# A change to a kernel

A Trainium2 kernel in Tile. Each change is traced through the code before it is run; then its result is given, and at the end why.

## The inputs

From the reference program:

~~~python
kernel_name = 'mk_conv_preact_d2_conv_nchw16_601811'
def setup_inputs(seed: int = 0):
    np.random.seed(seed)
    _w = jnp.asarray
    def _rec_inputs():
        import jax
        import jax.numpy as jnp
        _gk = jax.random.key(seed)
        x = -0.0003929 + 0.9999 * jax.random.normal(jax.random.fold_in(_gk, 1), (16, 16, 256, 256), jnp.float32)
        return x
    x = _rec_inputs()
    def _L0_conv_setup():
        import jax, jax.numpy as jnp
        import numpy as np
        K_SIZE = 3
        PAD = K_SIZE // 2
        def _diag_L(n, k):
            half = k // 2
            d = np.zeros(n, dtype=np.float32)
            d[:half] = 1.0
            d[n - half:] = 1.0
            if 2 * half < k:
                d[half] = 1.0
            return d
        def _circular_pad(w, H, W, k, p):
            w = jnp.roll(jnp.pad(jnp.flip(w, -1), ((0, 0), (0, 0), (0, 0), (0, W - k))), -p, axis=-1)
            w = jnp.roll(jnp.pad(jnp.flip(w, -2), ((0, 0), (0, 0), (0, H - k), (0, 0))), -p, axis=-2)
            return w
        key = jax.random.key(seed)
        kx, kw = jax.random.split(key)
        x = jax.random.normal(kx, (16, 16, 256, 256), dtype=jnp.float32)
        weight = jax.random.normal(kw, (16, 16, 3, 3), dtype=jnp.float32) * (2.0 / (16 * 9)) ** 0.5
        return {'x': x, 'weight': weight}
    _L0_conv_all = _L0_conv_setup()
    _L0_conv_in = {k: v for k, v in _L0_conv_all.items() if k in ('weight', )}
    del _L0_conv_all
    def _L1_conv_setup():
        import jax, jax.numpy as jnp
        import numpy as np
        TWO_PI = 2.0 * np.pi
        def _fftfreq(n, d):
            k = (jnp.arange(n) + n // 2) % n - n // 2
            return k.astype(jnp.float32) / (n * d)
        key = jax.random.key(seed)
        ks = jax.random.split(key, 7)
        B, Cin, Cout, Ny, Nx, M1, M2 = (16, 16, 16, 256, 256, 4, 4)
        scale = 1.0 / (Cin * Cout)
        def crand(k, shape):
            kr, ki = jax.random.split(k)
            return (scale * jax.random.uniform(kr, shape) + 1j * scale * jax.random.uniform(ki, shape)).astype(jnp.complex64)
        x = jax.random.normal(ks[0], (B, Cin, Ny, Nx), dtype=jnp.float32)
        ty = jnp.arange(Ny, dtype=jnp.float32).reshape(1, Ny)
        tx = jnp.arange(Nx, dtype=jnp.float32).reshape(1, Nx)
        weights_pole1 = crand(ks[1], (Cin, Cout, M1))
        weights_pole2 = crand(ks[2], (Cin, Cout, M2))
        weights_residue = crand(ks[3], (Cin, Cout, M1, M2))
        return {'x': x, 'ty': ty, 'tx': tx, 'weights_pole1': weights_pole1, 'weights_pole2': weights_pole2, 'weights_residue': weights_residue}
    _L1_conv_all = _L1_conv_setup()
    _L1_conv_in = {k: v for k, v in _L1_conv_all.items() if k in ('ty', 'tx', 'weights_pole1', 'weights_pole2', 'weights_residue', )}
    del _L1_conv_all
    return {
        "x": x,
        "L0_conv_weight": _L0_conv_in["weight"],
        "L1_conv_ty": _L1_conv_in["ty"],
        "L1_conv_tx": _L1_conv_in["tx"],
        "L1_conv_weights_pole1": _L1_conv_in["weights_pole1"],
        "L1_conv_weights_pole2": _L1_conv_in["weights_pole2"],
        "L1_conv_weights_residue": _L1_conv_in["weights_residue"],
    }
~~~

## The kernel

This version passes the check below. Parts that the changes do not touch are left out, as marked.

~~~python
from contextlib import ExitStack
import numpy as np
import concourse.bass as bass
import concourse.tile as tile
from concourse import mybir
from concourse._compat import with_exitstack
FP = mybir.dt.float32
AF = mybir.ActivationFunctionType
ALU = mybir.AluOpType
AX = mybir.AxisListType
PSUM = bass.MemoryType.PSUM
DRAM = bass.MemoryType.DRAM
B = 16
C = 16
N = 256
P = 128
PI = float(np.pi)
@with_exitstack
def conv_then_laplace_kernel(ctx: ExitStack, tc: tile.TileContext, a: dict, out: bass.AP):
    nc = tc.nc
    x = a["x"]
    cp = ctx.enter_context(tc.tile_pool(name="const", bufs=1))
    dp = ctx.enter_context(tc.tile_pool(name="scratch", bufs=1, space=DRAM))
    def const(name, shape, src=None):
        t = cp.tile(shape, FP, name=name, tag=name)
        nc.sync.dma_start(out=t, in_=a[name] if src is None else src)
        return t
# ... lines 28 to 30 left out
    o2 = cp.tile([P, B, 2, 16], FP, name="o2", tag="o2")
    proj = cp.tile([P, 2, B, 16, 2], FP, name="proj", tag="proj")
    jmat = cp.tile([P, 3, P], FP, name="jmat", tag="jmat")
    vD = [dp.tile([2, P, C, N], FP, name=f"vD{b}", tag=f"vD{b}") for b in range(B)]
    aD = dp.tile([P, 2 * C, N * B], FP, name="aD", tag="aD")
    yD = dp.tile([P, 2 * C, 4, 4, 16 * B], FP, name="yD", tag="yD")
    cD = dp.tile([P, 4, 8, N], FP, name="cD", tag="cD")
    hD = dp.tile([7, 2, C * C * 4], FP, name="hD", tag="hD")
    eD = [dp.tile([n, P, C, 2, P], FP, name=f"eD{n}", tag=f"eD{n}") for n in (2, 1)]
    def omega(o, k, d):
        nc.vector.tensor_scalar(o, k, d, 2.0 * PI, ALU.mult, ALU.mult)
    step = cp.tile([P, 2, 2], FP, name="step", tag="step")
    nc.sync.dma_start(out=step[:, 0], in_=a["ty"][:, 0:2].to_broadcast([P, 2]))
    nc.sync.dma_start(out=step[:, 1], in_=a["tx"][:, 0:2].to_broadcast([P, 2]))
    rd = cp.tile([P, 2], FP, name="rd", tag="rd")
    nc.vector.tensor_tensor(rd, step[:, :, 1], step[:, :, 0], ALU.subtract)
    nc.vector.tensor_scalar(rd, rd, float(N), None, ALU.mult)
    nc.vector.reciprocal(rd, rd)
    ptab = ExitStack()
    tp = ptab.enter_context(tc.tile_pool(name="tables", bufs=1))
    vmr = tp.tile([P, 2, B, C], FP, name="vmr", tag="vmr")
    tabE = tp.tile([P, C + 1, P], FP, name="tabE", tag="tabE")
    tabO = tp.tile([P, C + 1, P], FP, name="tabO", tag="tabO")
    hB = tp.tile([P, 2, C, P], FP, name="hB", tag="hB")
    coef = [tp.tile([P, C, 4, 4, 2], FP, name=f"coef{j}", tag=f"coef{j}") for j in range(2)]
# ... lines 56 to 58 left out
    wp = p1.enter_context(tc.tile_pool(name="conv_w", bufs=1))
    xp = p1.enter_context(tc.tile_pool(name="xt", bufs=5))
    vp = p1.enter_context(tc.tile_pool(name="vt", bufs=4))
    fp = p1.enter_context(tc.tile_pool(name="v_sums", bufs=2))
    jp = p1.enter_context(tc.tile_pool(name="junk", bufs=1))
    sp = p1.enter_context(tc.tile_pool(name="stats", bufs=2))
    sw = p1.enter_context(tc.tile_pool(name="setup", bufs=1))
    pc = p1.enter_context(tc.tile_pool(name="p_conv", bufs=6, space=PSUM))
    pst = p1.enter_context(tc.tile_pool(name="p_stat", bufs=1, space=PSUM))
    psu = p1.enter_context(tc.tile_pool(name="p_setup", bufs=1, space=PSUM))
    p1.enter_context(tc.manual_schedule())
    def load_x(b, h):
        t = xp.tile([P, 18, N + 2], FP, name="xt", tag="xt")
        nc.sync.dma_start(out=t, in_=x[b][:, 16 * h : 16 * h + 18])
        return t
    halves = {0: [load_x(0, 0)]}
    def load1(name, shape, pool=wp):
        t = pool.tile(shape, FP, name=name, tag=name)
        nc.sync.dma_start(out=t, in_=a[name])
        return t
    wband = load1("wband", [P, 2, 3, 32], tp)
    imask = load1("imask", [P, 2, 3, 32], tp)
    g128 = load1("g128", [P, P], tp)
    m16 = load1("m16", [P, C], tp)
    halves[0].append(load_x(0, 1))
    halves[1] = [load_x(1, h) for h in range(2)]
    nc.sync.dma_start(out=jmat, in_=a["jmat"])
    ones = tp.tile([P, P], FP, name="ones", tag="ones")
    nc.vector.memset(ones, 1.0)
    wsum = wp.tile([P, 4, 32], FP, name="wsum", tag="wsum")
    def sum_taps():
        nc.vector.tensor_reduce(wsum[:, 0], wband.rearrange("p h t m -> p m (h t)"), AX.X, ALU.add)
        nc.vector.tensor_scalar(wsum[:, 0], wsum[:, 0], 0.25, None, ALU.mult)
        for c in range(1, 4):
            nc.vector.tensor_copy(wsum[:, c], wsum[:, 0])
    def newton(sd, var, tmp):
        nc.vector.reciprocal(tmp, sd)
        nc.vector.tensor_tensor(tmp, tmp, var, ALU.mult)
        nc.vector.tensor_tensor(sd, sd, tmp, ALU.add)
        nc.vector.tensor_scalar(sd, sd, 0.5, None, ALU.mult)
    def x_stats(b):
        st = sp.tile([P, C, 6], FP, name="xst", tag="xst")
        def moments(j):
            r0 = 1 + 2 * (j % 8)
            nc.vector.bn_stats(st[:, j, :], halves[b][j // 8][:, r0 : r0 + 2, 1 : N + 1])
        for j in range(8):
            yield 38 - j, lambda: moments(j)
        for j in range(8, C):
            yield 33 - j // 2, lambda: moments(j)
        q = sp.tile([P, 12], FP, name="xq", tag="xq")
        mean, pvar, mu, d, e, var, sd, tmp, r, nb, bias = (q[:, j : j + 1] for j in range(11))
        yield 24, lambda: nc.vector.bn_aggr(q[:, 0:2], st)
        def spread(lhs, rhs):
            ps = pst.tile([P, 512], FP, name="ps_stat", tag="ps_stat")
            nc.tensor.matmul(ps[:, 0:1], lhsT=lhs, rhs=rhs, start=True, stop=True)
            return ps[:, 0:1]
        ps = []
        yield 18, lambda: ps.append(spread(g128, mean))
        def about_mean():
            nc.vector.tensor_copy(mu, ps[0])
            nc.vector.tensor_tensor(d, mean, mu, ALU.subtract)
            nc.vector.scalar_tensor_tensor(e, d, d, pvar, ALU.mult, ALU.add)
        yield 17, about_mean
        yield 14, lambda: ps.append(spread(g128, e))
        def root():
            nc.vector.tensor_scalar(var, ps[1], 1e-5, None, ALU.add)
            nc.scalar.activation(sd, var, AF.Sqrt)
        yield 12, root
        wc = sp.tile([P, 2, 3, 32], FP, name="wc", tag="wc")
        def conv_weights():
            newton(sd, var, tmp)
            nc.vector.reciprocal(r, sd)
            nc.vector.scalar_tensor_tensor(
                wc.rearrange("p h t m -> p (h t m)"),
                wband.rearrange("p h t m -> p (h t m)"),
                r,
                imask.rearrange("p h t m -> p (h t m)"),
                ALU.mult,
                ALU.add,
            )
            nc.vector.tensor_scalar(nb, mu, r, -1.0, ALU.mult, ALU.mult)
        yield 9, conv_weights
        yield 5, lambda: ps.append(spread(wsum.rearrange("p c m -> p (c m)"), nb))
        def biases():
            nc.vector.tensor_copy(bias, ps[2])
            nc.vector.tensor_scalar(shift[:, b : b + 1], mu, -1.0, None, ALU.mult)
            ready[b] = wc, bias
        yield 3, biases
    vst = tp.tile([P, B, 4, 6], FP, name="vst", tag="vst")
    sums = tp.tile([P, 2, B, 12], FP, name="sums", tag="sums")
    shift = tp.tile([P, B], FP, name="shift", tag="shift")
    def mirror(g, b, u, lo, hi):
        both = fp.tile([P, 2, 2, N], FP, name="vsum", tag="vsum")
        nc.vector.tensor_tensor(both, lo, hi, ALU.add)
        nc.vector.tensor_tensor(lo, lo, hi, ALU.subtract)
        folded.append((g + 3, b, u, (both, lo)))
    def conv(g):
        for c in range(4):
            for r in range(4):
                at = g if r < 2 else g - 3
                if not 0 <= at < 24 * B:
                    continue
                b, u, n = at // 24, at // 6 % 4, at % 6
                phase, tap = n // 3, n % 3
                if n == 0 and c == 0:
                    acc[r] = pc.tile([P, 2, N], FP, name="ps_conv", tag="ps_conv")
                q = 8 * (u % 2) + c + phase + (r < 2)
                rows = slice(32 * r, 32 * r + 32)
                nc.tensor.matmul(
                    acc[r][32 * c : 32 * c + 32],
                    lhsT=ready[b][0][rows, phase, tap],
                    rhs=halves[b][u // 2][rows, q : q + 5 : 4, 2 - tap : 2 - tap + N],
                    start=n == 0,
                    stop=n == 5,
                )
        for r in (0, 1) if g % 6 == 5 else (2, 3) if g % 6 == 2 else ():
            at = g if r < 2 else g - 3
            if not 0 <= at < 24 * B:
                continue
            b, u = at // 24, at // 6 % 4
            if r % 2 == 0:
                vt = vp.tile([P, 2, 2, N], FP, name="vt", tag="vt")
                acc["v", r // 2] = vt
            col = slice(3 * u + r - 1, 3 * u + r)
            by_sums = {"accum_out": sums[:, 0, b, col]} if r else {}
            nc.scalar.activation(vt[:, r % 2], acc[r], AF.Identity, bias=ready[b][1], **by_sums)
            if r == 0:
                later.append((g + 2, lambda b=b, u=u, v=vt[:, 0]: nc.vector.bn_stats(vst[:, b, u], v)))
            if r % 2 == 0:
                continue
            for k in (1,) if r == 1 else (2, 3):
                col = slice(3 * u + k - 1, 3 * u + k)
                junk = jp.tile([P, 2, N], FP, name="junk", tag="junk")
                nc.scalar.activation(
                    junk,
                    vt[:, k % 2],
                    AF.Square,
                    bias=shift[:, b : b + 1],
                    accum_out=sums[:, 1, b, col],
                )
            if r == 3:
                later.append((g + 2, lambda g=g, b=b, u=u, lo=acc["v", 0], hi=vt: mirror(g, b, u, lo, hi)))
        while later and (later[0][0] <= g or g >= 24 * B + 2):
            later.pop(0)[1]()
        if g % 24 == 4 and g >= 24:
            nc.vector.bn_aggr(ms[:, g // 24 - 1], vst[:, g // 24 - 1])
        while folded and (folded[0][0] <= g or g >= 24 * B + 2):
            _, b, u, tiles = folded.pop(0)
            for j, t in enumerate(tiles):
                for r in range(2):
                    y = 64 * r + 16 * u
                    nc.sync.dma_start(
                        out=vD[b][j, y : y + 16].rearrange("(t y) c x -> (y c) t x", t=2),
                        in_=t[:, r],
                    )
    ms = tp.tile([P, B, 2], FP, name="ms", tag="ms")
    vs = tp.tile([P, 6, B], FP, name="vs", tag="vs")
    vrhs = tp.tile([P, 2, B, C], FP, name="vrhs", tag="vrhs")
    def v_stats(b0, b1, bank):
        bs, nb = slice(b0, b1), b1 - b0
        n = 12.0 * 512
        m1, v1 = ms[:, bs, 0], ms[:, bs, 1]
        m2, v2, d, mean, mu, e = (vs[:, j, bs] for j in range(6))
        tt, ts, st = (
            nc.vector.tensor_tensor,
            nc.vector.tensor_scalar,
            nc.vector.scalar_tensor_tensor,
        )
        nc.vector.tensor_reduce(m2, sums[:, 0, bs], AX.X, ALU.add)
        nc.vector.tensor_reduce(v2, sums[:, 1, bs], AX.X, ALU.add)
        ts(m2, m2, 1 / n, None, ALU.mult)
        tt(d, m2, shift[:, bs], ALU.add)
        tt(d, d, d, ALU.mult)
        st(v2, v2, 1 / n, d, ALU.mult, ALU.subtract)
        st(mean, m2, 3.0, m1, ALU.mult, ALU.add)
        ts(mean, mean, 0.25, None, ALU.mult)
        yield
        ps = bank()[:, 0:nb]
        nc.tensor.matmul(ps, lhsT=g128, rhs=mean, start=True, stop=True)
        yield
        nc.vector.tensor_copy(mu, ps)
        for m, v in ((m1, v1), (m2, v2)):
            tt(d, m, mu, ALU.subtract)
            tt(d, d, d, ALU.mult)
            tt(v, v, d, ALU.add)
        st(e, v2, 3.0, v1, ALU.mult, ALU.add)
        ts(e, e, 0.25, None, ALU.mult)
        r = vrhs[:, :, bs]
        shape = [P, nb, C]
        for j, z in enumerate((mean, e)):
            tt(
                r[:, j],
                m16.unsqueeze(1).to_broadcast(shape),
                z.unsqueeze(2).to_broadcast(shape),
                ALU.mult,
            )
        yield
        ps = bank()[:, 0 : 2 * nb * C]
        nc.tensor.matmul(
            ps, lhsT=ones, rhs=r.rearrange("p s b c -> p s (b c)"), start=True, stop=True
        )
        yield
        pm, pv = (
            ps[:, nb * C * j : nb * C * (j + 1)].rearrange("p (b c) -> p b c", b=nb)
            for j in range(2)
        )
        var, sd = r[:, 0], r[:, 1]
        ts(var, pv, 1e-5, None, ALU.add)
        nc.scalar.activation(sd, var, AF.Sqrt)
        ts(vmr[:, 1, bs], pm, -4.0, None, ALU.mult)
        yield
        newton(sd, var, vmr[:, 0, bs])
        nc.vector.reciprocal(vmr[:, 0, bs], sd)
    def make_poles():
        pz = sw.tile([P, 64, 16], FP, name="s_pz", tag="s_pb")
# ... lines 274 to 276 left out
        yield
        tt, st = nc.vector.tensor_tensor, nc.vector.scalar_tensor_tensor
        top = sw.tile([P, 2], FP, name="s_top", tag="s_top")
        nc.vector.tensor_scalar(top, rd, 2.0 * PI * P, None, ALU.mult)
        tt(r2, re, re, ALU.mult)
        tt(t, im, im, ALU.mult)
        tt(m, r2, t, ALU.add)
        tt(sq, r2, t, ALU.subtract)
        st(nb, re, -2.0, im, ALU.mult, ALU.mult)
        for side in range(2):
            e = slice(8 * side, 8 * side + 8)
# ... lines 288 to 290 left out
        nc.vector.reciprocal(qi, qi)
        st(qr, re, -1.0, qi, ALU.mult, ALU.mult)
        tt(qi, qi, t, ALU.mult)
        nc.vector.tensor_scalar(im, im, -1.0, None, ALU.mult)
        yield
        nc.sync.dma_start(
            out=hD.rearrange("c s (p e) -> p (c s) e", e=8),
            in_=pz[:, 0:7].rearrange("p c (s e) -> p (c s) e", e=8),
        )
        yield
        yield
    def make_hat(side):
        hatT = wp.tile([P, 6 * N], FP, name="hatT", tag="hatT")
        hatT = hatT[:, 0 : 2 * N].rearrange("p (j e t) -> p j e t", j=2, e=2)
        nc.sync.dma_start(out=hatT, in_=a[f"hatT{side}"])
        om = sw.tile([P, 3], FP, name="s_kcol", tag="s_kcol")
        nc.sync.dma_start(out=om[:, 0:1], in_=a["kcol"])
        om1, om2, scale = (om[:, j : j + 1] for j in range(3))
        to = ((tabE[:, 1:], tabO[:, :C]), (hB[:, 0], hB[:, 1]))[side]
        n = C * C * 2
        for half in range(2):
            tags = "s_re0", "s_re1", "s_pb", "s_im0", "s_im1", "s_den0", "s_den1"
            tiles = [
                sw.tile([P, 2 * n if t == "s_pb" else n], FP, name=t, tag=t)[:, 0:n] for t in tags
            ]
            pr, npi, m, sq, nb, g, b2 = tiles
            at = slice(half * n, half * n + n)
            for j in range(5):
                nc.sync.dma_start(out=tiles[j], in_=hD[j, side, at].partition_broadcast(P))
            yield
            yield
            if half == 0:
                omega(om1, om1, rd[:, side : side + 1])
                nc.vector.tensor_tensor(om2, om1, om1, ALU.mult)
                nc.vector.tensor_scalar(scale, cols[:, 17:18], -1.0, 1.0, ALU.mult, ALU.add)
                nc.vector.tensor_tensor(scale, scale, om1, ALU.add)
                nc.vector.tensor_scalar(hatT[:, 1], hatT[:, 1], scale, None, ALU.mult)
            yield
            nc.scalar.activation(g, sq, AF.Square, bias=om2)
            nc.scalar.activation(b2, nb, AF.Square)
            yield
            nc.gpsimd.tensor_tensor(g, g, b2, ALU.add)
            yield
            nc.vector.reciprocal(g, g)
            yield
            for z in (pr, npi, nb):
                nc.gpsimd.tensor_tensor(z, z, g, ALU.mult)
            yield
            nc.vector.scalar_tensor_tensor(sq, sq, om2, g, ALU.add, ALU.mult)
            yield
            nc.vector.scalar_tensor_tensor(pr, m, om2, pr, ALU.add, ALU.mult)
            nc.vector.scalar_tensor_tensor(npi, m, om2, npi, ALU.subtract, ALU.mult)
            for j, z in ((5, sq), (6, nb)):
                nc.sync.dma_start(out=z[0:1], in_=hD[j, side, at].unsqueeze(0))
            yield
            yield
            for eo in range(2):
                hv = to[eo].rearrange("p i (m r) -> p i m r", r=2)[:, 8 * half : 8 * half + 8]
                for ri, parts in enumerate(((pr, sq), (npi, nb))):
                    ps = psu.tile([P, 512], FP, name="ps_setup", tag="ps_setup")
                    for j, src in enumerate(parts):
                        nc.tensor.matmul(
                            ps, lhsT=hatT[:, j, eo], rhs=src, start=j == 0, stop=j == 1
                        )
                    yield
                    nc.scalar.copy(hv[:, :, :, ri], ps.rearrange("p (i m) -> p i m", i=8))
                    yield
    def make_coef():
        rs = sw.tile([P, C, 4, 2], FP, name="s_rs", tag="s_th")
        nc.sync.dma_start(out=rs, in_=a["res_kq"])
        yield
        yield
        u = sw.tile([P, 4, C, 4], FP, name="s_u", tag="s_rn")
        m0, m1 = cols[:, 0:1], cols[:, 1:2]
        rr, ri = rs[:, :, :, 0], rs[:, :, :, 1]
        nc.vector.tensor_scalar(u[:, 0], rr, m0, None, ALU.mult)
        nc.vector.tensor_scalar(u[:, 1], ri, m0, None, ALU.mult)
        nc.vector.tensor_scalar(u[:, 2], ri, m1, None, ALU.mult)
        nc.vector.tensor_scalar(u[:, 3], rr, m1, None, ALU.mult)
        nc.vector.tensor_tensor(u[:, 0], u[:, 0], u[:, 2], ALU.subtract)
        nc.vector.tensor_tensor(u[:, 1], u[:, 1], u[:, 3], ALU.add)
        nc.vector.tensor_scalar(u[:, 2], u[:, 1], -1.0, None, ALU.mult)
        for k in range(4):
            mk = cols[:, 12 + k : 13 + k]
            for part, s, src in ((0, 0, 0), (0, 1, 2), (1, 0, 1), (1, 1, 0)):
                nc.vector.tensor_scalar(coef[part][:, :, k, :, s], u[:, src], mk, None, ALU.mult)
        yield
    def make_exps(which):
        pl = sw.tile([P, C, 2], FP, name="s_pl", tag="s_pl")
        nc.sync.dma_start(out=pl, in_=a[f"pole_e{which + 1}"])
        t = sw.tile([P, N], FP, name="s_t", tag="s_t")
        nc.sync.dma_start(out=t, in_=a[("ty", "tx")[which]].to_broadcast([P, N]))
        sign, phase, turns = (cols[:, 2 + 3 * which + j : 3 + 3 * which + j] for j in range(3))
        pim = sw.tile([P, C], FP, name="s_pim", tag="s_pim")
        nc.vector.tensor_scalar(pim, pl[:, :, 1], sign, None, ALU.mult)
        yield
        for q in range(8):
            th = sw.tile([P, 2, N], FP, name="s_th", tag="s_th")
            rn = sw.tile([P, 2, N], FP, name="s_rn", tag="s_rn")
            ex = sw.tile([P, 2, N], FP, name="s_ex", tag=f"s_ex{q % 2}")
            for j in range(2):
                i = 2 * q + j
                nc.gpsimd.tensor_scalar(th[:, j], t, pim[:, i : i + 1], None, ALU.mult)
                nc.scalar.activation(ex[:, j], t, AF.Exp, scale=pl[:, i, 0:1])
            nc.gpsimd.tensor_scalar(rn, th, 1.0 / (2 * PI), turns, ALU.mult, ALU.add)
            magic = 1.5 * 2.0**23
            nc.gpsimd.tensor_scalar(rn, rn, magic, None, ALU.add)
            nc.gpsimd.tensor_scalar(rn, rn, magic, None, ALU.subtract)
            yield
            c1 = 6.28125
            c2 = float(np.float32(1.93500518798828125e-3))
            c3 = 2 * np.pi - c1 - c2
            for c in (c1, c2, c3):
                nc.vector.scalar_tensor_tensor(th, rn, -float(c), th, ALU.mult, ALU.add)
            nc.vector.tensor_scalar(th, th, phase, 3.1415925, ALU.add, ALU.min)
            nc.vector.tensor_scalar(th, th, -3.1415925, None, ALU.max)
            yield
            nc.scalar.activation(th, th, AF.Sin)
            yield
            nc.gpsimd.tensor_tensor(th, th, ex, ALU.mult)
            for op, eo in ((ALU.add, 0), (ALU.subtract, 1)):
                nc.gpsimd.tensor_tensor(
                    ex[:, :, eo * P : eo * P + P], th[:, :, 0:P], th[:, :, N - 1 : P - 1 : -1], op
                )
            yield
            for o in range(2 - which):
                nc.sync.dma_start(
                    out=eD[which][o, :, 2 * q : 2 * q + 2].rearrange("p i e t -> p i (e t)"),
                    in_=ex,
                )
    def make_c():
        space = wp.tile([P, 6 * N], FP, name="s_space", tag="hatT")
        om = space[:, 0:N]
        rk = space[:, N : N + 128].rearrange("p (k q r) -> p k q r", k=C, q=4)
        pk = space[:, N + 128 : N + 160].rearrange("p (k r) -> p k r", k=C)
        t1 = space[:, N + 160 : N + 224].rearrange("p (k q) -> p k q", k=C)
        z = space[:, 2 * N : 2 * N + 64].rearrange("p (j k) -> p j k", j=4)
        rc = space[:, 3 * N : 4 * N].rearrange("p (s k q r) -> p s k q r", s=2, k=C, q=4)
        nc.sync.dma_start(out=pk, in_=a["pole1_ip"])
        nc.sync.dma_start(out=rk, in_=a["res_ip"])
        nc.sync.dma_start(out=om, in_=a["kslot"].to_broadcast([P, N]))
        yield
        yield
        omega(om, om, rd[:, 0:1])
# ... lines 435 to 437 left out
        nc.vector.tensor_scalar(t1, ri, m1, 0.5, ALU.mult, ALU.mult)
        nc.vector.tensor_scalar(rc[:, 0, :, :, 0], rr, m0, 0.5, ALU.mult, ALU.mult)
        nc.vector.tensor_tensor(rc[:, 0, :, :, 0], rc[:, 0, :, :, 0], t1, ALU.subtract)
        nc.vector.tensor_scalar(t1, rr, m1, 0.5, ALU.mult, ALU.mult)
        nc.vector.tensor_scalar(rc[:, 0, :, :, 1], ri, m0, 0.5, ALU.mult, ALU.mult)
        nc.vector.tensor_tensor(rc[:, 0, :, :, 1], rc[:, 0, :, :, 1], t1, ALU.add)
        nc.vector.tensor_copy(rc[:, 1, :, :, 0], rc[:, 0, :, :, 0])
        nc.vector.tensor_scalar(rc[:, 1, :, :, 1], rc[:, 0, :, :, 1], -1.0, None, ALU.mult)
        nm1 = sw.tile([P, 1], FP, name="s_nm1", tag="s_nm1")
        nc.vector.tensor_scalar(nm1, m1, -1.0, None, ALU.mult)
# ... lines 448 to 454 left out
        for k0 in range(0, C, 2):
            at = k0 // 2 % 2
            den = sw.tile([P, 2, N], FP, name="s_cden", tag=f"s_den{at}")
            num = sw.tile([P, 2, N], FP, name="s_num", tag=f"s_re{at}")
            for j in range(2):
                k = k0 + j
                nc.gpsimd.tensor_scalar(den[:, j], om, npi[:, k : k + 1], None, ALU.add)
                nc.gpsimd.tensor_tensor(den[:, j], den[:, j], den[:, j], ALU.mult)
                nc.gpsimd.tensor_scalar(den[:, j], den[:, j], pr2[:, k : k + 1], None, ALU.add)
                nc.gpsimd.tensor_scalar(num[:, j], om, nm1, s0[:, k : k + 1], ALU.mult, ALU.add)
            yield
            nc.vector.reciprocal(den, den)
            w = sw.tile([P, 2, 4, 2, 4, 8], FP, name="s_w", tag=f"s_im{at}")
            for odd in range(2):
                for st in range(2):
                    nc.gpsimd.tensor_tensor(
                        w[:, odd, :, st],
                        kmask.rearrange("p (a b) -> p a b", a=4)
                        .unsqueeze(3)
                        .to_broadcast([P, 4, 4, 8]),
                        rc[:, st, k0 + odd]
                        .rearrange("p a b -> p (a b)")
                        .unsqueeze(1)
# ... lines 478 to 482 left out
            yield
            nc.gpsimd.tensor_tensor(num, num, den, ALU.mult)
            yield
            yield
            c4 = sw.tile([P, 4, N], FP, name="s_c", tag="s_pb")
            for i0 in range(0, 4, 2):
                c = c4[:, i0 : i0 + 2]
                ps = psu.tile([P, 2, N], FP, name="ps_setup", tag="ps_setup")
                for ii in range(2):
                    for odd in range(2):
                        halves_of = num[:, odd].rearrange("p (h n) -> p h n", h=2)
                        for st in range(2):
                            at = 64 * odd + 32 * st
                            nc.tensor.matmul(
                                ps[at : at + 32, ii].rearrange("p (h n) -> p h n", h=2),
                                lhsT=w[:, odd, i0 + ii, st].rearrange("p i m -> p (i m)"),
                                rhs=halves_of[:, ::-1] if st else halves_of,
                                start=True,
                                stop=True,
# ... lines 502 to 510 left out
    def chain(*gens):
        for gen in gens:
            yield from gen
    ready, acc, later, folded = {}, {}, [], []
    for j, (_, piece) in enumerate(x_stats(0)):
        if j == 8:
# ... lines 517 to 519 left out
    for b in range(1, B):
        at_step.setdefault(max(0, 24 * b - 40), []).append((b, x_stats(b)))
    going = []
    tables = (
        (2, 0, chain(make_poles(), make_hat(0), make_hat(1), make_c())),
        (5, 1, chain(make_exps(0), make_exps(1), make_coef())),
    )
    early = v_stats(0, B - 4, lambda: pst.tile([P, 512], FP, name="ps_stat", tag="ps_stat"))
    for g in range(24 * B + 3):
        conv(g)
        if g > 24 * (B - 4) + 8 and g % 3 == 0:
            next(early, None)
        b, n = divmod(g, 24)
        if b + 2 < B and n == 3:
            halves[b + 2] = [load_x(b + 2, 0)]
        if b + 2 < B and n == 15:
            halves[b + 2].append(load_x(b + 2, 1))
        for b, gen in at_step.get(g, ()):
            going.append([b, gen, next(gen)])
        for it in list(going):
            while it[2] is not None and g >= 24 * it[0] - it[2][0]:
                it[2][1]()
                it[2] = next(it[1], None)
# ... lines 543 to 552 left out
    def pool(stage, name, bufs=1, **kw):
        return stage.enter_context(tc.tile_pool(name=name, bufs=bufs, reuse_waits="tile", **kw))
# ... lines 555 to 561 left out
    kp = pool(p1, "b_const")
    pa = pool(p1, "p_y", 3, space=PSUM)
    px = pool(p1, "p_x", 4, space=PSUM)
    pd = pool(p1, "p_d", space=PSUM)
    p1.enter_context(tc.manual_schedule())
    sgn = kp.tile([P, 2], FP, name="sgn", tag="sgn")
# ... lines 568 to 570 left out
    def load_v(i, b0, eng=nc.sync):
        s = sp.tile([P, 2, 4, N], FP, name="s", tag="s")
        for j in range(4):
            eng.dma_start(
                out=s[:, :, j], in_=vD[b0 + j][:, :, i, :].rearrange("h y x -> y h x")
            )
        return s
    def fold(i, b0, s):
        vf = f1.tile([P, 2, 2, 4, P], FP, name="vf", tag="vf")
        lo, hi = s[:, :, :, 0:P], s[:, :, :, N - 1 : P - 1 : -1]
        for j in range(4):
            nc.vector.scalar_tensor_tensor(
                vf[:, 0, 0, j], lo[:, 0, j], vmr[:, 1, b0 + j, i : i + 1], hi[:, 0, j], ALU.add, ALU.add
            )
        nc.vector.tensor_tensor(vf[:, 0, 1], lo[:, 1], hi[:, 1], ALU.add)
        vq = fp.tile([P, 2, 2, 4, 2, 64], FP, name="vq", tag="vq")
        def again(xo, eng):
            lo, hi = vf[:, xo, :, :, 0:64], vf[:, xo, :, :, P - 1 : 63 : -1]
            eng.tensor_tensor(vq[:, xo, :, :, 0], lo, hi, ALU.add)
            eng.tensor_tensor(vq[:, xo, :, :, 1], lo, hi, ALU.subtract)
        again(0, nc.vector)
        nc.vector.tensor_tensor(vf[:, 1], lo, hi, ALU.subtract)
        again(1, nc.gpsimd)
        return vq.rearrange("p e o b h x -> p e o b (h x)")
    def lines(i, b0, vf, t, j):
        for xo in range(2):
            ps = pa.tile([P, 512], FP, name="ps_y", tag="ps_y")
# ... lines 598 to 613 left out
            nc.scalar.activation(
                t[:, xo, j].rearrange("p l n -> p (l n)"),
                ps[:, 0:384],
                AF.Copy,
                scale=vmr[:, 0, b0 + j, i : i + 1],
            )
    def columns(i, b0, t, spec, psd):
# ... lines 621 to 631 left out
        for j in range(0, 4, 2):
            ps = [px.tile([P, 2, 2, P], FP, name="ps_x", tag="ps_x") for _ in range(2)]
            for h in range(2):
                rows = slice(64 * h, 64 * h + 64)
                for xo in range(2):
# ... lines 637 to 643 left out
                    )
            pairs.append((j, *(z.rearrange("p b t f -> p t f b") for z in ps)))
        lo, hi = slice(0, P), slice(P, N)
        st = nc.vector.scalar_tensor_tensor
        qs = []
        for j, even, odd in pairs:
            q = kpp.tile([P, 2, P, 2], FP, name="q", tag="q")
            nc.scalar.copy(q, odd)
            qs.append(q)
        for (j, even, odd), q in zip(pairs, qs):
            bs = slice(b0 + j, b0 + j + 2)
            st(spec[:, 0, lo, bs], q[:, 1], m, even[:, 0], ALU.mult, ALU.add)
            st(spec[:, 1, lo, bs], q[:, 0], m, even[:, 1], ALU.mult, ALU.subtract)
            st(spec[:, 0, hi, bs], even[:, 0], n, q[:, 1], ALU.mult, ALU.add)
            st(spec[:, 1, hi, bs], even[:, 1], n, q[:, 0], ALU.mult, ALU.subtract)
        return pairs, qs
    def first_slots(b0, spec, pairs, qs):
        flat = spec.rearrange("p r f b -> p (r f) b")
        for (j, even, odd), q in zip(pairs, qs):
            bs = slice(b0 + j, b0 + j + 2)
            nc.vector.tensor_copy(flat[:, 0:385:384, bs], even[:, :, 0])
            nc.gpsimd.tensor_tensor(
                flat[:, 256:127:-128, bs],
                q[:, :, 0],
                sgn.unsqueeze(2).to_broadcast([P, 2, 2]),
                ALU.mult,
            )
    def project(i, psd):
        for part in range(2):
            cf = coef[part][:, i].rearrange("p k q s -> p (k q s)")
            cf = cf.unsqueeze(1).to_broadcast([P, B, 32])
            ac = proj[:, part].rearrange("p b m s -> p b (m s)")
            if i == 0:
                nc.vector.tensor_tensor(ac, psd, cf, ALU.mult)
            else:
                pr = prp.tile([P, B, 32], FP, name="pr", tag="pr")
                nc.vector.tensor_tensor(pr, psd, cf, ALU.mult)
                nc.gpsimd.tensor_tensor(ac, ac, pr, ALU.add)
    units = [(i, b0) for i in range(C) for b0 in range(0, B, 4)]
    loaded = {u: load_v(*units[u], nc.scalar) for u in range(3)}
    vq = fold(*units[0], loaded.pop(0))
    nc.vector.bn_aggr(ms[:, B - 1], vst[:, B - 1])
    rest = v_stats(B - 4, B, lambda: pa.tile([P, 512], FP, name="ps_y", tag="ps_y"))
    last = None
    for u in range(len(units) + 1):
        at = units[u] if u < len(units) else None
        if at is not None:
            now = vq
            t = lp.tile([P, 2, 4, 3, P], FP, name="t", tag="t")
# ... lines 693 to 700 left out
        if last is not None:
            i, b0 = last[:2]
            if b0 == 0:
                spec = ap.tile([P, 2, N, B], FP, name="spec", tag="spec")
                psd = pd.tile([P, B, 32], FP, name="psd", tag="psd")
# ... lines 706 to 729 left out
    up = pool(p2, "uv")
    wp = pool(p2, "w", 2)
    g1 = pool(p2, "sg1")
    pg = pool(p2, "p_s", 4, space=PSUM)
    pm = pool(p2, "p_mix", 4, space=PSUM)
    def new_sg(g):
        return (g0, g1)[g % 2].tile([P, N, 2 * C], FP, name="sg", tag="sg")
    abd = [
        (a0, a1)[j // 2].tile([P, 4, 4, 16, B], FP, name=f"abd{j}", tag=f"abd{j}")
        for j in range(4)
    ]
    ct = tp.tile([P, 4, 8, N], FP, name="ct", tag="ct")
    nc.sync.dma_start(out=ct, in_=cD)
    p2k = kp.tile([P, 32, 2], FP, name="p2k", tag="p2k")
    nc.sync.dma_start(out=p2k, in_=a["pole2_k"])
    omg = kp.tile([P, 33, 4], FP, name="kgrp", tag="kgrp")
    nc.sync.dma_start(out=omg, in_=a["kgrp"])
    omega(omg, omg, rd[:, 1:2])
    mcol = kp.tile([P, 9], FP, name="mcol", tag="mcol")
# ... lines 749 to 752 left out
    prU = kp.tile([P, 4, 32], FP, name="prU", tag="prU")
    pims = kp.tile([P, 32], FP, name="pims", tag="pims")
# ... lines 755 to 758 left out
    def weights(g):
        shape = [P, 32, 4]
        u = up.tile([P, 4, 32, 4], FP, name="u", tag="u")
        w, den, e, f = (u[:, j] for j in range(4))
        pr2, pre, pim = (prU[:, j].unsqueeze(2).to_broadcast(shape) for j in range(3))
        nc.vector.tensor_tensor(
            w,
            omg[:, g].unsqueeze(1).to_broadcast(shape),
            pims.unsqueeze(2).to_broadcast(shape),
            ALU.subtract,
        )
        nc.vector.tensor_tensor(den, w, w, ALU.mult)
# ... lines 771 to 773 left out
        nc.vector.scalar_tensor_tensor(e, w, m1, pre, ALU.mult, ALU.add)
        nc.vector.scalar_tensor_tensor(f, w, nm0, pim, ALU.mult, ALU.add)
        yield
        v = up.tile([P, 32, 2, 2, 4], FP, name="v", tag="v")
# ... lines 778 to 781 left out
        wt = wp.tile([P, 4, 8, 2, 32], FP, name="w", tag="w")
        full = [P, 64, 4, 8]
        nc.gpsimd.tensor_tensor(
            wt.rearrange("p a k o (i m) -> p (a k o) i m", i=4),
            v.rearrange("p a o r s -> p (a o) (r s)").unsqueeze(2).to_broadcast(full),
# ... lines 787 to 790 left out
    def at_once(steps):
        while True:
            try:
                next(steps)
            except StopIteration as e:
                return e.value
    def sums(kk, w):
        ps = [pg.tile([P, 2, N], FP, name="ps_s", tag="ps_s") for _ in range(2)]
# ... lines 799 to 810 left out
    def first_sums():
        wt, w128 = at_once(weights(0)), at_once(weights(32))
        sg = new_sg(0)
        other = up.tile([P, 2, 2 * C], FP, name="other", tag="other")
# ... lines 815 to 823 left out
        for h in range(2):
            o, d = sg[:, P * h], other[:, h]
            nc.vector.tensor_tensor(d, d, o, ALU.subtract)
            nc.vector.scalar_tensor_tensor(o, d, fixrow, o, ALU.mult, ALU.add)
        return sg
    def finish_projections():
        accs = up.tile([P, 2, B, 16], FP, name="accs", tag="u")
        nc.vector.tensor_tensor(accs, proj[:, :, :, :, 0], proj[:, :, :, :, 1], ALU.add)
        for ro in range(2):
            ps = pm.tile([P, B, 16], FP, name="ps_o", tag="ps_mix")
            nc.tensor.matmul(ps, lhsT=jmat[:, 0], rhs=accs[:, ro], start=True, stop=False)
            nc.tensor.matmul(ps, lhsT=jmat[:, 2 - ro], rhs=accs[:, 1 - ro], start=False, stop=True)
            nc.vector.tensor_copy(o2[:, :, ro], ps)
    def load(g, jq):
        for s in range(4):
            nc.sync.dma_start(
                out=abd[jq][s::4, s].rearrange("r c j b -> r c (j b)"),
                in_=aD[4 * g + s].rearrange("r (c h n) -> r c h n", c=4, h=4)[:, :, jq],
            )
    def mix(n, sg, yt):
        ps = pm.tile([P, 4, 2, 4, B], FP, name="ps_mix", tag="ps_mix")
# ... lines 845 to 860 left out
    def store(g, jq, yt):
        for c in range(4):
            nc.sync.dma_start(
                out=yD[4 * g : 4 * g + 4, :, c, jq].rearrange("s k n -> k s n"),
                in_=yt[32 * c : 32 * c + 32, c % 2].rearrange("p (s b) j -> p s (b j)", s=4),
            )
    def unmix_first():
        z2 = yp.tile([P, 2, 4, 256], FP, name="z2", tag="yt")
        z, t = z2[:, 0], z2[:, 1]
        at = yD[0]
# ... lines 871 to 873 left out
        lo, hi = z[:, 0:2], z[:, 2:4]
# ... lines 875 to 890 left out
    for g in range(32):
# ... lines 892 to 894 left out
        for n in range(4):
# ... lines 896 to 898 left out
            yt = yp.tile([P, 2, 4 * B, 16], FP, name="yt", tag="yt")
# ... lines 900 to 936 left out
    et = ep.tile([P, C, 2, P], FP, name="et", tag="et")
    turned = eD[0].rearrange("o p k e t -> (o p) k e t")
    inv = kp.tile([P, 5, P], FP, name="inv", tag="inv")
# ... lines 940 to 943 left out
    def load_images(yk, b0, rows, eng):
        at = slice(16 * b0, 16 * b0 + 64)
        eng.dma_start(
            out=yk[rows].rearrange("p r h c b j -> p (r h c) (b j)")[:, :, at],
            in_=yD[rows, 0:2].rearrange("p r c h n -> p (r c h) n")[:, :, at],
        )
    def load_tables(k, eng=nc.gpsimd):
        eng.dma_start(out=et[:, k], in_=eD[1][0, :, k])
        ey = eyp.tile([P, 4, 2, P], FP, name="ey", tag="ey")
        for j in range(4):
            eng.dma_start(out=ey[:, j], in_=turned[P - 32 * j : 2 * P - 32 * j, k])
        return ey
    def load_quarter(k, n, yk):
        r, h = divmod(n, 2)
        nc.sync.dma_start(
            out=yk[:, r, h].rearrange("p c b j -> p (c b j)"),
            in_=yD[:, 2 * k + r, 2 * h : 2 * h + 2].rearrange("p c h n -> p (c h n)"),
        )
    def load_v(k, b0):
        vl = vp.tile([P, 2, 4, N], FP, name="vl", tag="vl")
        for j in range(4):
            nc.sync.dma_start(
                out=vl[:, :, j], in_=vD[b0 + j][:, :, k, :].rearrange("h y x -> y h x")
            )
        return vl
    def combine(b0, yk):
        bs = slice(b0, b0 + 4)
        u = up.tile([P, 4, 4, P], FP, name="u", tag="ud")
# ... lines 972 to 986 left out
    def transient_x(k, b0):
        ps_h = [pf.tile([P, 2, N], FP, name="ps_h", tag="ps_f")[:, 0] for _ in range(4)]
# ... lines 989 to 999 left out
        hs = hsp.tile([P, 4, N], FP, name="hs", tag="hs")
# ... lines 1001 to 1003 left out
    def along_x(u):
        ps = pp.tile([P, 4, P], FP, name="ps_p", tag="ps_p")
        for n, (at, tab) in enumerate(((0, cx), (3, sx), (1, nsx), (2, cx))):
            nc.tensor.matmul(ps[:, at], lhsT=u[:, n], rhs=tab, start=True, stop=True)
        pt = hp.tile([P, 2, N], FP, name="pt", tag="pt")
        nc.scalar.copy(pt, ps.rearrange("p (e n) x -> p e (n x)", e=2))
        return pt
    def along_y(ey, hs, pt, r):
        ps = pf.tile([P, 2, N], FP, name="ps_f", tag="ps_f")
        for e, tab in ((0, cosY), (1, sinY)):
            nc.tensor.matmul(ps[:, e], lhsT=tab, rhs=pt[:, e], start=True, stop=False)
            nc.tensor.matmul(ps[:, e], lhsT=ey[:, e], rhs=hs, start=False, stop=True)
        q = qp.tile([P, 2, P], FP, name="q", tag="q")
        nc.scalar.copy(q, ps[:, :, P:N])
        nc.vector.tensor_tensor(r[:, :, 0:P], ps[:, :, 0:P], q, ALU.add)
        nc.vector.tensor_tensor(r[:, :, N - 1 : P - 1 : -1], ps[:, :, 0:P], q, ALU.subtract)
    def put_out(k, b0, r, vl):
        nc.vector.scalar_tensor_tensor(r, vl, 0.5, r, ALU.mult, ALU.add)
        ol = op.tile([P, 2, 4, N], FP, name="ol", tag="ol")
        nc.vector.tensor_tensor(ol[:, 0], r[:, 0], r[:, 1], ALU.add)
        nc.vector.tensor_tensor(ol[:, 1], r[:, 0], r[:, 1], ALU.subtract)
        for h in range(2):
            nc.sync.dma_start(
                out=out[k, b0 : b0 + 4, h].rearrange("b y x -> y b x"), in_=ol[:, h]
            )
    units = [(k, b0) for k in range(C) for b0 in range(0, B, 4)]
    yk = y0.tile([P, 2, 2, 8, B, 16], FP, name="yk", tag="yk")
# ... lines 1031 to 1037 left out
    def load_ahead(n):
        nonlocal y_next
        k, quarter = n // 4 + 1, n % 4
        if k < C:
            if quarter == 0:
                y_next = (y0, y1)[k % 2].tile([P, 2, 2, 8, B, 16], FP, name="yk", tag="yk")
            load_quarter(k, quarter, y_next)
# ... lines 1045 to 1047 left out
    for n, (k, b0) in enumerate(units):
# ... lines 1049 to 1060 left out
        r = rp.tile([P, 2, 4, N], FP, name="r", tag="r")
# ... lines 1062 to 1094 left out
    th = 2 * np.pi * (np.outer(j, j) % N) / N
# ... lines 1096 to 1100 left out
    lo, hi = t[..., :64], t[..., :63:-1]
# ... lines 1102 to 1122 left out
    st = p // 32 % 2
# ... lines 1124 to 1142 left out
    same = p[:, None] // 2 == p[None] // 2
# ... lines 1144 to 1165 left out
    def pairs(z):
        z = np.ascontiguousarray(z)
        return z.view(np.float32).reshape(z.shape + (2,))
    p1, p2, rs = (
        pairs(np.asarray(z))
        for z in (L1_conv_weights_pole1, L1_conv_weights_pole2, L1_conv_weights_residue)
    )
# ... lines 1173 to 1183 left out
def kernel(**inputs):
# ... lines 1185 to 1188 left out
    for name, v in {**_laid_out(**inputs), **_constants()}.items():
        arrays[f"in_{name}"] = v
        args[name] = nc.dram_tensor(f"in_{name}", v.shape, mybir.dt.from_np(v.dtype), kind="ExternalInput").ap()
    out = nc.dram_tensor("out_y", (C, B, 2, P, N), FP, kind="ExternalOutput").ap()
# ... lines 1193 to 1198 left out
~~~

## The check

Each version is built for the chip and then run in the instruction-level simulator with its race detector on. The run must end, and the outputs must be finite and agree with the reference within bounds. A version can fail by a data race, a semaphore race, a deadlock, NaN or inf, wrong values, a read of memory that it has not written, or a refusal by the build. The simulator fills memory that was never written with NaN and refuses most reads of bytes that still belong to an earlier tile. Tile gives a tile its slot at its first write; tiles of one tag take their slots in the order in which the code first writes them, while other ready work may be reordered; a deadlock over slots is found when the kernel is built.

## Change 1, to the kernel above

~~~diff
--- before.py
+++ after.py
@@ -104,26 +104,26 @@
         for j in range(8):
             yield 38 - j, lambda: moments(j)
         for j in range(8, C):
-            yield 33 - j // 2, lambda: moments(j)
+            yield 30 - j // 2, lambda: moments(j)
         q = sp.tile([P, 12], FP, name="xq", tag="xq")
         mean, pvar, mu, d, e, var, sd, tmp, r, nb, bias = (q[:, j : j + 1] for j in range(11))
-        yield 24, lambda: nc.vector.bn_aggr(q[:, 0:2], st)
+        yield 22, lambda: nc.vector.bn_aggr(q[:, 0:2], st)
         def spread(lhs, rhs):
             ps = pst.tile([P, 512], FP, name="ps_stat", tag="ps_stat")
             nc.tensor.matmul(ps[:, 0:1], lhsT=lhs, rhs=rhs, start=True, stop=True)
             return ps[:, 0:1]
         ps = []
-        yield 18, lambda: ps.append(spread(g128, mean))
+        yield 17, lambda: ps.append(spread(g128, mean))
         def about_mean():
             nc.vector.tensor_copy(mu, ps[0])
             nc.vector.tensor_tensor(d, mean, mu, ALU.subtract)
             nc.vector.scalar_tensor_tensor(e, d, d, pvar, ALU.mult, ALU.add)
-        yield 17, about_mean
-        yield 14, lambda: ps.append(spread(g128, e))
+        yield 16, about_mean
+        yield 13, lambda: ps.append(spread(g128, e))
         def root():
             nc.vector.tensor_scalar(var, ps[1], 1e-5, None, ALU.add)
             nc.scalar.activation(sd, var, AF.Sqrt)
-        yield 12, root
+        yield 11, root
         wc = sp.tile([P, 2, 3, 32], FP, name="wc", tag="wc")
         def conv_weights():
             newton(sd, var, tmp)
@@ -137,7 +137,7 @@
                 ALU.add,
             )
             nc.vector.tensor_scalar(nb, mu, r, -1.0, ALU.mult, ALU.mult)
-        yield 9, conv_weights
+        yield 8, conv_weights
         yield 5, lambda: ps.append(spread(wsum.rearrange("p c m -> p (c m)"), nb))
         def biases():
             nc.vector.tensor_copy(bias, ps[2])
@@ -151,7 +151,7 @@
         both = fp.tile([P, 2, 2, N], FP, name="vsum", tag="vsum")
         nc.vector.tensor_tensor(both, lo, hi, ALU.add)
         nc.vector.tensor_tensor(lo, lo, hi, ALU.subtract)
-        folded.append((g + 3, b, u, (both, lo)))
+        folded.append((g + 5, b, u, (both, lo)))
     def conv(g):
         for c in range(4):
             for r in range(4):
@@ -197,7 +197,7 @@
                     accum_out=sums[:, 1, b, col],
                 )
             if r == 3:
-                later.append((g + 2, lambda g=g, b=b, u=u, lo=acc["v", 0], hi=vt: mirror(g, b, u, lo, hi)))
+                later.append((g + 3, lambda g=g, b=b, u=u, lo=acc["v", 0], hi=vt: mirror(g, b, u, lo, hi)))
         while later and (later[0][0] <= g or g >= 24 * B + 2):
             later.pop(0)[1]()
         if g % 24 == 4 and g >= 24:
@@ -300,7 +300,7 @@
         yield
         yield
     def make_hat(side):
-        hatT = wp.tile([P, 6 * N], FP, name="hatT", tag="hatT")
+        hatT = wp.tile([P, 4 * N], FP, name="hatT", tag="hatT")
         hatT = hatT[:, 0 : 2 * N].rearrange("p (j e t) -> p j e t", j=2, e=2)
         nc.sync.dma_start(out=hatT, in_=a[f"hatT{side}"])
         om = sw.tile([P, 3], FP, name="s_kcol", tag="s_kcol")
@@ -356,7 +356,7 @@
                     nc.scalar.copy(hv[:, :, :, ri], ps.rearrange("p (i m) -> p i m", i=8))
                     yield
     def make_coef():
-        rs = sw.tile([P, C, 4, 2], FP, name="s_rs", tag="s_th")
+        rs = sw.tile([P, C, 4, 2], FP, name="s_rs", tag="s_th0")
         nc.sync.dma_start(out=rs, in_=a["res_kq"])
         yield
         yield
@@ -384,48 +384,62 @@
         pim = sw.tile([P, C], FP, name="s_pim", tag="s_pim")
         nc.vector.tensor_scalar(pim, pl[:, :, 1], sign, None, ALU.mult)
         yield
-        for q in range(8):
-            th = sw.tile([P, 2, N], FP, name="s_th", tag="s_th")
-            rn = sw.tile([P, 2, N], FP, name="s_rn", tag="s_rn")
-            ex = sw.tile([P, 2, N], FP, name="s_ex", tag=f"s_ex{q % 2}")
-            for j in range(2):
-                i = 2 * q + j
-                nc.gpsimd.tensor_scalar(th[:, j], t, pim[:, i : i + 1], None, ALU.mult)
-                nc.scalar.activation(ex[:, j], t, AF.Exp, scale=pl[:, i, 0:1])
-            nc.gpsimd.tensor_scalar(rn, th, 1.0 / (2 * PI), turns, ALU.mult, ALU.add)
-            magic = 1.5 * 2.0**23
-            nc.gpsimd.tensor_scalar(rn, rn, magic, None, ALU.add)
-            nc.gpsimd.tensor_scalar(rn, rn, magic, None, ALU.subtract)
-            yield
-            c1 = 6.28125
-            c2 = float(np.float32(1.93500518798828125e-3))
-            c3 = 2 * np.pi - c1 - c2
-            for c in (c1, c2, c3):
-                nc.vector.scalar_tensor_tensor(th, rn, -float(c), th, ALU.mult, ALU.add)
-            nc.vector.tensor_scalar(th, th, phase, 3.1415925, ALU.add, ALU.min)
-            nc.vector.tensor_scalar(th, th, -3.1415925, None, ALU.max)
-            yield
-            nc.scalar.activation(th, th, AF.Sin)
-            yield
-            nc.gpsimd.tensor_tensor(th, th, ex, ALU.mult)
-            for op, eo in ((ALU.add, 0), (ALU.subtract, 1)):
-                nc.gpsimd.tensor_tensor(
-                    ex[:, :, eo * P : eo * P + P], th[:, :, 0:P], th[:, :, N - 1 : P - 1 : -1], op
-                )
-            yield
-            for o in range(2 - which):
-                nc.sync.dma_start(
-                    out=eD[which][o, :, 2 * q : 2 * q + 2].rearrange("p i e t -> p i (e t)"),
-                    in_=ex,
-                )
+        magic = 1.5 * 2.0**23
+        c1 = 6.28125
+        c2 = float(np.float32(1.93500518798828125e-3))
+        c3 = 2 * np.pi - c1 - c2
+        for q0 in range(0, 8, 2):
+            ths, exs = ([], [])
+            for q in (q0, q0 + 1):
+                th = sw.tile([P, 2, N], FP, name="s_th", tag=f"s_th{q % 2}")
+                rn = sw.tile([P, 2, N], FP, name="s_rn", tag="s_rn")
+                ths.append(th)
+                for j in range(2):
+                    nc.gpsimd.tensor_scalar(
+                        th[:, j], t, pim[:, 2 * q + j : 2 * q + j + 1], None, ALU.mult
+                    )
+                nc.gpsimd.tensor_scalar(rn, th, 1.0 / (2 * PI), turns, ALU.mult, ALU.add)
+                nc.gpsimd.tensor_scalar(rn, rn, magic, None, ALU.add)
+                nc.gpsimd.tensor_scalar(rn, rn, magic, None, ALU.subtract)
+                if q == q0:
+                    for z in (q0, q0 + 1):
+                        ex = sw.tile([P, 2, N], FP, name="s_ex", tag=f"s_ex{z % 2}")
+                        exs.append(ex)
+                        for j in range(2):
+                            i = 2 * z + j
+                            nc.scalar.activation(ex[:, j], t, AF.Exp, scale=pl[:, i, 0:1])
+                yield
+                for c in (c1, c2, c3):
+                    nc.vector.scalar_tensor_tensor(th, rn, -float(c), th, ALU.mult, ALU.add)
+                nc.vector.tensor_scalar(th, th, phase, 3.1415925, ALU.add, ALU.min)
+                nc.vector.tensor_scalar(th, th, -3.1415925, None, ALU.max)
+                yield
+            for th in ths:
+                nc.scalar.activation(th, th, AF.Sin)
+            yield
+            for q, th, ex in zip((q0, q0 + 1), ths, exs):
+                nc.gpsimd.tensor_tensor(th, th, ex, ALU.mult)
+                for op, eo in ((ALU.add, 0), (ALU.subtract, 1)):
+                    nc.gpsimd.tensor_tensor(
+                        ex[:, :, eo * P : eo * P + P],
+                        th[:, :, 0:P],
+                        th[:, :, N - 1 : P - 1 : -1],
+                        op,
+                    )
+                yield
+                for o in range(2 - which):
+                    nc.sync.dma_start(
+                        out=eD[which][o, :, 2 * q : 2 * q + 2].rearrange("p i e t -> p i (e t)"),
+                        in_=ex,
+                    )
     def make_c():
-        space = wp.tile([P, 6 * N], FP, name="s_space", tag="hatT")
+        space = wp.tile([P, 4 * N], FP, name="s_space", tag="hatT")
         om = space[:, 0:N]
         rk = space[:, N : N + 128].rearrange("p (k q r) -> p k q r", k=C, q=4)
         pk = space[:, N + 128 : N + 160].rearrange("p (k r) -> p k r", k=C)
         t1 = space[:, N + 160 : N + 224].rearrange("p (k q) -> p k q", k=C)
-        z = space[:, 2 * N : 2 * N + 64].rearrange("p (j k) -> p j k", j=4)
-        rc = space[:, 3 * N : 4 * N].rearrange("p (s k q r) -> p s k q r", s=2, k=C, q=4)
+        z = space[:, 3 * N : 3 * N + 64].rearrange("p (j k) -> p j k", j=4)
+        rc = space[:, 2 * N : 3 * N].rearrange("p (s k q r) -> p s k q r", s=2, k=C, q=4)
         nc.sync.dma_start(out=pk, in_=a["pole1_ip"])
         nc.sync.dma_start(out=rk, in_=a["res_ip"])
         nc.sync.dma_start(out=om, in_=a["kslot"].to_broadcast([P, N]))
@@ -527,7 +541,7 @@
     early = v_stats(0, B - 4, lambda: pst.tile([P, 512], FP, name="ps_stat", tag="ps_stat"))
     for g in range(24 * B + 3):
         conv(g)
-        if g > 24 * (B - 4) + 8 and g % 3 == 0:
+        if g - 24 * (B - 4) in (9, 14, 17, 38, 41, 44):
             next(early, None)
         b, n = divmod(g, 24)
         if b + 2 < B and n == 3:
~~~

### Trace

1. The hunks, in order.
- x_stats: offsets for moments j>=8 (33 to 30), bn_aggr (24 to 22), spread, about_mean, spread, root and conv_weights (now 17, 16, 13, 11, 8). Tags xst, xq, ps_stat, wc.
- mirror: `folded` due at g+5 instead of g+3 (vt, vsum, vD).
- conv: mirror queued for g+3 instead of g+2.
- make_hat and make_c: tag hatT from 6N to 4N floats; z and rc change places within it.
- make_coef: tag s_th becomes s_th0.
- make_exps: works in pairs of q, with tags s_th0 and s_th1.
- early v_stats: six listed steps instead of every third.

2. x_stats order. The offsets run 38..31, then 26,26,25,25,24,24,23,23, then 22, 17, 16, 13, 11, 8, 5, 3. They never rise, so each piece still follows its producer. `moments(j)` runs before the generator advances, so j is the intended value.
- First-half load for batch b is at 24b-45 and its first read at 24b-38.
- Second-half load is at 24b-33 and its read at 24b-26.
- `ready[b]` is set at 24b-3, before conv(24b). For b=1 the last piece is at g=21.

3. xq slots, bufs=2. Batch b+1 first writes q at 24(b+1)-22 = 24b+2, in the slot of batch b-1. The last reader there is `bias=ready[b][1]` for r=2,3 with at=g-3=24b-1, so g=24b+2. `conv(g)` is emitted before the stats loop, so the read precedes the write. wc for b+1 is written at 24b+16, long after the last conv of b-1 at 24b+2. xst for b+1 starts at 24b-14, after the aggregate of b-1 at 24b-46.

4. Does any x_stats pair overlap on the single ps_stat bank? Batch b uses it in [24b-17, 24b-16], [24b-13, 24b-11] and [24b-5, 24b-3]. Batch b+1 begins at 24b+7. These are disjoint.

5. Early v_stats also takes ps_stat, so a spread between its matmul and its read could cross: PE would wait for a VectorE read that sits behind a VectorE instruction waiting on PE. With 24(B-4)=288 the six calls fall at 297, 302, 305, 326, 329, 332. The generator has five yields, so six calls finish it.
- First matmul at 302, `tensor_copy(mu, ps)` at 305. Batch 13 (312) has spread 295/read 296, spread 299/root 301, conv_weights 304, spread 307/read 309. Nothing in 302..305 touches the bank.
- Second matmul at 326, reads of pm and pv at 329. Batch 14 (336) has spread 323/root 325, conv_weights 328, spread 331/read 333. Again clear.
- The last call, newton, at 332 touches no PSUM.
The new numbers fit between the x_stats uses, so no crossed wait arises.

6. Inputs of the first early call at 297: ms for batch 11 comes from bn_aggr at g=292, and its last sums from conv(290). Both are emitted earlier. vmr is consumed only after the loop.

7. mirror and the `later` list. For unit u, bn_stats is queued at 6u+5 due 6u+7, and mirror at 6u+8 due 6u+11. The next bn_stats, queued at 6u+11, is due 6u+13. Due times rise along the list, so popping from the front delays nothing. bn_stats reads vt[:,0] before mirror overwrites `lo`; the Square activations were emitted at 6u+5 and 6u+8. Batch aggregation at 24(b+1)+4 follows the last bn_stats at 24(b+1)+1.

8. vt slots, bufs=4. `folded` is due at (6u+8)+5 = 6u+13, two steps after mirror at 6u+11. The fourth tile after unit u's first is written at 6u+17; the first tile's DMA is emitted at 6u+13. The fourth tile after the second (6u+8) is written at 6u+20, after mirror. So each slot wait points at work emitted earlier.

9. The last trip: g=24B+2=386 and 386%6=2, so the last mirror is queued there. The condition `g >= 24 * B + 2` pops it at once, and then its folded entry, in that same conv call. All vD writes are emitted.

10. make_exps, first pair q=0,1. q=0 writes th0 and rn; ACT writes ex0 and ex1; VectorE reduces th0. Then q=1 writes th1 and reuses rn, whose old readers have been emitted. Sin covers both tiles. The zip pairs each th with its own ex, because exs is filled in the order q0, q0+1 when `q == q0`. A middle pair, q=4,5: ex0 and ex1 replace tiles whose DMAs for q=2,3 were emitted before the new pair began. The last pair, 6,7, emits its last DMA on the resumption that enters the next generator. Indices 2q and 2q+1 still cover 0..15, and arithmetic and operand engines are the same. GpSimd stays in SBUF.

11. GpSimd hazards: th is multiplied, then read reversed along the free axis. That crosses no partitions; Tile supplies the semaphores, and the Trainium skill ties cross-core staleness to partitions written by a different core.

12. Pace: each make_exps goes from 1+32 yields to 1+4·7=29, so the chain shortens. Its driver is among the omitted lines, but fewer resumptions need no extra steps in a loop of fixed length.

13. make_coef: rs needs 16·4·2=128 floats in s_th0, which holds 512. make_exps(1) has emitted every use of s_th0 before the chain reaches it.

14. make_hat uses only hatT columns 0..2N=512, inside 4N=1024.

15. make_c: om 0..255, rk 256..383, pk 384..415, t1 416..479, rc 512..767 (2·16·4·2=256 floats), z 768..831. These are disjoint and below 1024. Could an omitted line address space beyond 4N? No printed line does; lines 435 to 437, 448 to 454, 478 to 482 and 502 to 510 are left out and stay undecided.

16. Space: hatT shrinks by 2N·4=2048 bytes per partition; th gains one 2048-byte tile. The printed net is zero, so no refusal for space follows.

17. Nothing found fails. The riskiest new access is the early v_stats use of the single ps_stat bank, closed by `in (9, 14, 17, 38, 41, 44)` falling between the x_stats spreads. The remaining doubt is the omitted make_c lines. The forecast is a pass.

Verdict before the run: it passes the check (chance of passing: 89 in 100).

### Result

The version passed the check. It also gave the right result on a Trainium2 chip.

## Why change 1 passed

A near version deadlocked:

~~~text
DeadlockException: Deadlock detected!
Tile ps_stat_8083 (needed by I-8084, InstMatmult from kernel.py::113) is waiting for a slot of tag 'ps_stat' (without tag= or offset=, a tile's tag is its name) of pool 'p_stat' (bufs=1); all of that tag's slots are held by ps_stat_7911.
If the tiles on a line above must be live at the same time, raise bufs= for their tag or give some of them another tag.
  line 1207, in kernel: with tile.TileContext(nc) as tc:
~~~

From that version to this one:

~~~diff
--- before.py
+++ after.py
@@ -542,5 +542,5 @@
     for g in range(24 * B + 3):
         conv(g)
-        if g > 24 * (B - 4) + 8 and g % 12 == 0:
+        if g - 24 * (B - 4) in (9, 14, 17, 38, 41, 44):
             next(early, None)
         b, n = divmod(g, 24)
~~~

The riskiest place is the one-slot `ps_stat` bank, which the batch statistics and the early `v_stats` share. With `ps_stat` at `bufs=1`, a tile keeps its slot until its last read. If `spread` is emitted while the early tile is still unread, and the early tile's read is emitted only after VectorE work waiting on that same `spread`, PE waits for a VectorE read that stands behind that work.

The new line puts the calls at g = 297, 302, 305, 326, 329 and 332. The early tiles are held over 302 to 305 and 326 to 329. Batch 13 holds the bank over 295 to 296, 299 to 301 and 307 to 309; batch 14 over 319 to 320, 323 to 325 and 331 to 333. None overlap.

The near version, with `g % 12 == 0`, calls at 300, 312, 324, 336, 348 and 360. Its first early matmul is at 312 and its read, `nc.vector.tensor_copy(mu, ps)`, at 324, so batch 14's `spread` at 319 falls between. The message fits: a matmul at kernel.py::113, which counts to the matmul in `spread`, waits for the one slot held by `ps_stat_7911`. That this is the 312 tile against the 319 `spread` is likely; the message names no g. The code gives the schedule; the message gives the slot rule.

The trace in hindsight. The forecast was right. Step 5 decided it, naming both the bank and the crossed wait that the near version met; its call steps and the intervals of batches 13 and 14 recount correctly. No step in it fails. Steps 12 and 15 rested on left-out lines: the driver of `tables`, and the rest of `make_c` inside the smaller `space`. The pass settles both for this version: the table steps complete, and no omitted line breaks the new 4N layout. Step 16 gave only a printed net of zero bytes, and the build accepted it.

To carry over. When a change moves the steps at which two generators share a one-slot PSUM tag, list every write-to-last-read interval by step number and check that no write of one falls between the other's write and its later-emitted read.
